# Buffer counts of the left-operand sums for the second-level products in a two-level Strassen-style fused FFN kernel

A Trainium2 kernel in Tile, reviewed for correctness before it was run.

## The reference

~~~python
import numpy as np
import jax
import jax.numpy as jnp
def _softmax(x, axis=-1):
    return jax.nn.softmax(x, axis=axis)
def _gelu(x):
    return jax.nn.gelu(x, approximate=True)
def _silu(x):
    return jax.nn.silu(x)
def _sigmoid(x):
    return jax.nn.sigmoid(x)
def _layernorm(x, axis=-1, eps=1e-05):
    m = jnp.mean(x, axis=axis, keepdims=True)
    v = jnp.var(x, axis=axis, keepdims=True)
    return (x - m) / jnp.sqrt(v + eps)
def _scatter_add(tgt, idx, src, axis=0):
    return tgt.at[idx].add(src)
def _segment_sum(src, seg, n):
    return jax.ops.segment_sum(src, seg, n)
kernel_name = 'mk_adaln_ffn_d1_seqx_r4_e95f4a'
def setup_inputs(seed: int=0):
    np.random.seed(seed)
    _w = jnp.asarray
    def _rec_inputs():
        import jax
        import jax.numpy as jnp
        _rk = jax.random.key(seed)
        x = -7.109e-05 + 0.9999 * jax.random.normal(jax.random.fold_in(_rk, 1), (64, 64, 1024), jnp.float32)
        _lenS = 64 - jax.random.randint(jax.random.fold_in(_rk, 7), (64,), 0, max(1, 64 // 4) + 1, jnp.int32)
        _lenS2 = 64 - jax.random.randint(jax.random.fold_in(_rk, 8), (64,), 0, max(1, 64 // 4) + 1, jnp.int32)
        itok_B_0_15 = jax.random.randint(jax.random.fold_in(_rk, 11), (64,), 0, 16, jnp.int32)
        return (x, itok_B_0_15)
    x, itok_B_0_15 = _rec_inputs()
    def _L0_cond_setup():
        import jax, jax.numpy as jnp
        import numpy as np
        B, C, T = (64, 64, 1024)
        S, D = (16, 64)
        key = jax.random.key(seed)
        k1, k2, k3 = jax.random.split(key, 3)
        x = jax.random.normal(k1, (B, C, T), dtype=jnp.float32)
        condition = jax.random.randint(k2, (B,), 0, S, dtype=jnp.int64)
        bound = float(np.sqrt(6.0 / C))
        weights = jax.random.uniform(k3, (S, C, D), dtype=jnp.float32, minval=-bound, maxval=bound)
        return {'x': x, 'condition': condition, 'weights': weights}
    _L0_cond_all = _L0_cond_setup()
    _L0_cond_in = {k: v for k, v in _L0_cond_all.items() if k in ('weights',)}
    del _L0_cond_all
    def _L0_ffn_setup():
        import jax, jax.numpy as jnp
        import numpy as np
        BATCH, SEQ, D = (2, 512, 1024)
        K, TOPK, RANK = (64, 16, 16)
        ALPHA = 32.0
        SCALING = ALPHA / RANK
        key = jax.random.key(seed)
        k1, k2, k3, k4 = jax.random.split(key, 4)
        x = jax.random.normal(k1, (BATCH, SEQ, D), dtype=jnp.float32)
        A = jax.random.normal(k2, (K, RANK, D), dtype=jnp.float32) * 0.02
        B = jax.random.normal(k3, (K, D, RANK), dtype=jnp.float32) * 0.02
        Wr = jax.random.normal(k4, (K, D), dtype=jnp.float32) * 0.02
        return {'x': x, 'A': A, 'B': B, 'Wr': Wr}
    _L0_ffn_all = _L0_ffn_setup()
    _L0_ffn_in = {k: v for k, v in _L0_ffn_all.items() if k in ('A', 'B', 'Wr')}
    del _L0_ffn_all
    return {'x': x, 'itok_B_0_15': itok_B_0_15, 'L0_cond_weights': _L0_cond_in['weights'], 'L0_ffn_A': _L0_ffn_in['A'], 'L0_ffn_B': _L0_ffn_in['B'], 'L0_ffn_Wr': _L0_ffn_in['Wr']}
def reference(x, itok_B_0_15, L0_cond_weights, L0_ffn_A, L0_ffn_B, L0_ffn_Wr):
    import jax
    import jax.numpy as jnp
    def _L0_cond_ref(x, condition, weights):
        import jax, jax.numpy as jnp
        import numpy as np
        B, C, T = (64, 64, 1024)
        S, D = (16, 64)
        W = weights[condition]
        return jnp.einsum('bct,bcd->bdt', x, W)
    def _L0_ffn_ref(x, A, B, Wr):
        import jax, jax.numpy as jnp
        import numpy as np
        BATCH, SEQ, D = (2, 512, 1024)
        K, TOPK, RANK = (64, 16, 16)
        ALPHA = 32.0
        SCALING = ALPHA / RANK
        prefix = x.shape[:-1]
        xf = x.reshape(-1, x.shape[-1])
        N = xf.shape[0]
        scores = xf @ Wr.T
        top_vals, top_idx = jax.lax.top_k(scores, TOPK)
        gates = jax.nn.softmax(top_vals, axis=-1)
        G = jnp.zeros((N, K), xf.dtype).at[jnp.arange(N)[:, None], top_idx].set(gates)
        h = jnp.einsum('nd,krd->nkr', xf, A)
        out = jnp.einsum('nkr,kdr->nd', h * G[:, :, None], B)
        return (out * SCALING).reshape(*prefix, -1)
    x = x + _L0_ffn_ref(_L0_cond_ref(x, itok_B_0_15, L0_cond_weights), L0_ffn_A, L0_ffn_B, L0_ffn_Wr)
    return x
_drawn_inputs = setup_inputs
def setup_inputs(seed=0):
    import zlib
    import numpy as np
    out = dict(_drawn_inputs(seed))
    spreads = {}
    factors = {}
    for name, (base, spread) in spreads.items():
        noise = np.random.default_rng([zlib.crc32(name.encode()), seed]).standard_normal(out[name].shape)
        drawn = base * np.exp(spread * noise) if base else spread * noise
        out[name] = jnp.asarray(drawn.astype(out[name].dtype))
    for name, factor in factors.items():
        out[name] = (out[name] * factor).astype(out[name].dtype)
    return out
~~~

## The kernel before

This version deadlocked:

~~~text
DeadlockException: Deadlock detected!
Tile w_st_3_1615 (needed by I-1618, InstDMACopy from kernel.py::119) is waiting for a slot of tag 'w_st' of pool 'small' (bufs=2); all of that tag's slots are held by w_st_1_267, w_st_2_1108.
Tile l_t2_1048 (needed by I-1052, InstTensorTensor from kernel.py::64) is waiting for a slot of tag 't2' of pool 'lp' (bufs=1); all of that tag's slots are held by l_t2_1010.
If the tiles on a line above must be live at the same time, raise bufs= for their tag or give some of them another tag.
  line 810, in kernel: with tile.TileContext(nc) as tc:
~~~

~~~python
from contextlib import ExitStack
import concourse.bass as bass
import concourse.tile as tile
from concourse import mybir
from concourse.bass import ds, ts
from concourse.masks import make_identity
from concourse._compat import with_exitstack
F32 = mybir.dt.float32
I32 = mybir.dt.int32
AF = mybir.ActivationFunctionType
ALU = mybir.AluOpType
PSUM = bass.MemoryType.PSUM
P = 128
BANK = 512
TOPK = 16
SCALING = 2.0
TAKEN = -3.0e38
TPG = 4
CH = 4
HN = TPG * P // 2
HALF = BANK // 2
RING = 12
KC = 16
@with_exitstack
def kernel_body(
    ctx: ExitStack,
    tc: tile.TileContext,
    x: bass.AP,
    x_t: bass.AP,
    cond: bass.AP,
    cw: bass.AP,
    a_t: bass.AP,
    b_t: bass.AP,
    wr_t: bass.AP,
    out: bass.AP,
):
    nc = tc.nc
    N, T = x.shape
    B = cond.shape[1]
    C, D = N // B, cw.shape[1]
    KR = b_t.shape[0] * b_t.shape[3] * b_t.shape[2]
    K = wr_t.shape[1]
    NT = N // P
    NG = NT // TPG
    HT = T // 2
    assert 2 * C == P and C == D and KR == T and HT == BANK == CH * P and TOPK == 16
    assert 2 * K == P and NT % TPG == 0
    const = ctx.enter_context(tc.tile_pool(name="const", bufs=1))
    blocks = ctx.enter_context(tc.tile_pool(name="blocks", bufs=1))
    extra = ctx.enter_context(tc.tile_pool(name="extra", bufs=3))
    xp = ctx.enter_context(tc.tile_pool(name="xp", bufs=1))
    small = ctx.enter_context(tc.tile_pool(name="small", bufs=2))
    acc = ctx.enter_context(tc.tile_pool(name="acc", bufs=8, space=PSUM))
    ctx.enter_context(tc.manual_schedule())
    apool = ctx.enter_context(tc.tile_pool(name="apool", bufs=1, side="right"))
    first_group = ctx.enter_context(ExitStack())
    bpool = first_group.enter_context(tc.tile_pool(name="bpool", bufs=1, side="right"))
    mp0 = first_group.enter_context(tc.tile_pool(name="mp0", bufs=5, side="right"))
    rp0 = first_group.enter_context(tc.tile_pool(name="rp0", bufs=3, side="right"))
    bsum = first_group.enter_context(tc.tile_pool(name="bsum", bufs=4, side="right"))
    def add(o, a, b):
        nc.vector.tensor_tensor(o, a, b, ALU.add)
    def sub(o, a, b):
        nc.vector.tensor_tensor(o, a, b, ALU.subtract)
    xq = {}
    def load_x(g: int, i: int, j: int, queue=nc.sync):
        t = xq[g, i, j] = xp.tile([P, CH, HN], F32, tag=f"x{i}{j}", name=f"x_{g}_{i}{j}")
        queue.dma_start(t, x_t[g, i, j])
    def load_block(name, src, r, c, pool, parts=1):
        t = pool.tile(src.shape[2:], F32, name=name)
        for k in range(parts):
            s = ts(k, CH // parts)
            nc.sync.dma_start(t[:, s, :], src[r, c][:, s, :])
        return t
    cond_b = const.tile([P, B], I32)
    load_x(0, 0, 0, nc.scalar)
    a11 = load_block("a11", a_t, 0, 0, apool, 2)
    nc.scalar.dma_start(cond_b, cond.to_broadcast([P, B]))
    load_x(0, 1, 0)
    a21 = load_block("a21", a_t, 1, 0, apool)
    load_x(0, 0, 1)
    load_x(0, 1, 1)
    a12 = load_block("a12", a_t, 0, 1, apool)
    wr_sb = bpool.tile([P, 2 * CH, K], F32, name="wr_sb")
    nc.sync.dma_start(wr_sb, wr_t.rearrange("(c p) k -> p c k", p=P))
    a22 = load_block("a22", a_t, 1, 1, apool)
    b12 = load_block("b12", b_t, 0, 1, bpool)
    b22 = load_block("b22", b_t, 1, 1, bpool)
    b11 = load_block("b11", b_t, 0, 0, bpool)
    b21 = load_block("b21", b_t, 1, 0, bpool)
    row_i = const.tile([P, 1], I32)
    nc.gpsimd.iota(row_i, [[0, 1]], base=0, channel_multiplier=1)
    row = const.tile([P, 1], F32)
    nc.vector.tensor_copy(row[:C], row_i[:C])
    nc.vector.tensor_scalar(row[C:], row_i[C:], float(C), None, ALU.subtract)
    idx = const.tile([P, NT], I32)
    for j in range(2):
        h = slice(j * C, (j + 1) * C)
        nc.vector.tensor_scalar(
            idx[h],
            cond_b[h].rearrange("p (n j) -> p n j", j=2)[:, :, j],
            float(C),
            row[h],
            ALU.mult,
            ALU.add,
        )
    ident = const.tile([P, P], F32)
    make_identity(nc, ident)
    idle = acc.tile([P, P], F32, tag="acc", name="idle")
    for _ in range(10):
        nc.tensor.matmul(idle, lhsT=ident, rhs=ident, start=True, stop=True)
    two_i = bpool.tile([P, K], F32, name="two_i")
    nc.vector.tensor_tensor(two_i, ident[:, 0:K], ident[:, K:P], ALU.add)
    ws = {}
    def gather(g: int):
        w_st = small.tile([P, TPG, D], F32, tag="w_st", name=f"w_st_{g}")
        for i in range(TPG):
            n = g * TPG + i
            nc.gpsimd.indirect_dma_start(
                out=w_st[:, i, :],
                out_offset=None,
                in_=cw,
                in_offset=bass.IndirectOffsetOnAxis(ap=idx[:, n : n + 1], axis=0),
            )
        ws[g] = w_st
    gather(0)
    hb = {
        (i, j): blocks.tile([P, CH, HN], F32, name=f"hb{i}{j}") for i in range(2) for j in range(2)
    }
    gg = blocks.tile([P, TPG * P], F32, name="gg")
    def scores_t(st):
        g = st["g"]
        s = acc.tile([P, 2, HN], F32, tag="acc", name=f"st_{g}")
        for h in range(2):
            for c in range(2 * CH):
                e = slice((c % 2) * K, (c % 2 + 1) * K)
                nc.tensor.matmul(
                    s[e, h, :],
                    lhsT=wr_sb[:, c, :],
                    rhs=xq[g, c // CH, h][:, c % CH, :],
                    start=(h == 0 and c < 2),
                    stop=(c >= 2 * CH - 2),
                    skip_group_check=True,
                )
        st_sb = bpool.tile([P, 2 * HN], F32, tag="st_sb", name=f"st_sb_{g}")
        nc.scalar.copy(st_sb, s.rearrange("p h n -> p (h n)"))
        st["st"] = st_sb
    def turn(st):
        g = st["g"]
        sp = acc.tile([P, TPG, K], F32, tag="acc", name=f"sp_{g}")
        for i in range(TPG):
            nc.tensor.matmul(
                sp[:, i, :], lhsT=st["st"][:, ts(i, P)], rhs=two_i, start=True, stop=True
            )
        zr = bpool.tile([P, TPG, K], F32, tag="zr", name=f"zr_{g}")
        nc.scalar.copy(zr, sp)
        st["zr"] = zr
    def scores(st):
        g = st["g"]
        sw = acc.tile([P, TPG, K], F32, tag="acc", name=f"sw_{g}")
        for i in range(TPG):
            for j in range(2):
                r = slice(j * C, (j + 1) * C)
                if "zr" in st:
                    nc.tensor.matmul(
                        sw[r, i, :],
                        lhsT=ws[g][r, i, :],
                        rhs=st["zr"][r, i, :],
                        start=True,
                        stop=True,
                    )
                    continue
                for k in range(2):
                    nc.tensor.matmul(
                        sw[r, i, ts(k, K // 2)].rearrange("p (d k) -> p d k", d=2),
                        lhsT=ws[g][r, i, :],
                        rhs=halves(st["z"][i // 2, k])[r, i % 2, :, HALF:],
                        start=True,
                        stop=True,
                    )
        scs = small.tile([P, TPG, K], F32, tag="sc", name=f"sc_{g}", bufs=1)
        nc.scalar.copy(scs, sw)
        st["sc"] = scs
    def route_top(st):
        g, scs = st["g"], st["sc"]
        top = small.tile([P, TPG, 16], F32, tag="tops", name=f"tops_{g}", bufs=1)
        neg = small.tile([P, TPG], F32, tag="negs", name=f"negs_{g}", bufs=1)
        e = small.tile([P, TPG, K], F32, tag="es", name=f"es_{g}", bufs=1)
        total = small.tile([P, TPG], F32, tag="totals", name=f"totals_{g}", bufs=1)
        inv = small.tile([P, TPG], F32, tag="invs", name=f"invs_{g}", bufs=1)
        for i in range(TPG):
            nc.vector.max(top[:, i, 0:8], scs[:, i, :])
        nc.vector.tensor_scalar(neg, top[:, :, 0], -1.0, None, ALU.mult)
        st.update(top=top, neg=neg, e=e, total=total, inv=inv)
    def exps(st, *tiles):
        for i in tiles:
            nc.scalar.activation(
                st["e"][:, i, :],
                st["sc"][:, i, :],
                AF.Exp,
                bias=st["neg"][:, i : i + 1],
                scale=1.0,
            )
    def rest(st, *tiles):
        g, top, e, total, inv = (st[k] for k in ("g", "top", "e", "total", "inv"))
        for i in tiles:
            left = small.tile([P, K], F32, tag="left", name=f"left_{g}_{i}", bufs=1)
            left2 = small.tile([P, K], F32, tag="left2", name=f"left2_{g}_{i}", bufs=1)
            nc.vector.match_replace(
                out=left,
                in_to_replace=top[:, i, 0:8],
                in_values=st["sc"][:, i, :],
                imm_value=TAKEN,
            )
            nc.vector.max(top[:, i, 8:16], left)
            nc.vector.match_replace(
                out=left2, in_to_replace=top[:, i, 8:16], in_values=left, imm_value=TAKEN
            )
            nc.vector.scalar_tensor_tensor(
                e[:, i, :],
                left2,
                TAKEN,
                e[:, i, :],
                ALU.is_le,
                ALU.mult,
                accum_out=total[:, i : i + 1],
            )
            if i + 1 == TPG:
                nc.vector.reciprocal(inv, total)
                nc.vector.tensor_scalar(inv, inv, SCALING, None, ALU.mult)
    def scaled(st):
        st["g2"] = []
        for i in range(TPG):
            g2 = small.tile([P, 2, K], F32, tag=f"g2_{i}", name=f"g2_{st['g']}_{i}", bufs=1)
            nc.scalar.activation(
                g2,
                st["e"][:, i, :].unsqueeze(1).to_broadcast([P, 2, K]),
                AF.Copy,
                scale=st["inv"][:, i : i + 1],
            )
            st["g2"].append(g2)
    def gates(st):
        gp = acc.tile([P, TPG, P], F32, tag="acc", name=f"gp_{st['g']}")
        for i in range(TPG):
            nc.tensor.transpose(gp[:, i, :], st["g2"][i].rearrange("p a k -> p (a k)"), ident)
        nc.scalar.copy(gg.rearrange("p (i n) -> p i n", n=P), gp)
    def halves(m):
        return m.rearrange("p s (d k) -> p s d k", d=2)
    def gated(st, i, j):
        g, z = st["g"], st["z"].pop((i, j))
        zp = [acc.tile([P, CH, 2, D], F32, tag="acc", name=f"zp_{g}_{i}{j}_{b}") for b in range(2)]
        for c in range(CH):
            for s in range(2):
                for b in range(2):
                    r = slice(b * C, (b + 1) * C)
                    for e in range(2):
                        nc.tensor.matmul(
                            zp[b][e * D : (e + 1) * D, c, s, :],
                            lhsT=halves(z)[r, s, c // 2, ds(c % 2 * P + e * D, D)],
                            rhs=ws[g][r, 2 * i + s, :],
                            start=True,
                            stop=True,
                        )
        def tokens(t):
            return t.rearrange("p c (s b d) -> p c s b d", s=2, b=2)
        g_ij = tokens(gg[:, ts(i, HN)].unsqueeze(1).to_broadcast([P, CH, HN]))
        for b in range(2):
            nc.vector.tensor_tensor(
                tokens(hb[j, i])[:, :, :, b, :], zp[b], g_ij[:, :, :, b, :], ALU.mult
            )
    def left_sums(l):
        l11, l12, l21, l22 = l[0, 0], l[1, 0], l[0, 1], l[1, 1]
        ops = {"p1": l11, "p2": l12, "p4": l22}
        def tile_of(p):
            ops[p] = extra.tile([P, CH, HN], F32, tag="ex", name=f"sum_{p}")
            return ops[p]
        def s3():
            sub(l21, l11, l21)
            ops["p7"] = l21
        def s2():
            sub(tile_of("p6"), l22, ops["p7"])
        def s1():
            add(tile_of("p5"), ops["p6"], l11)
        def s4():
            sub(tile_of("p3"), l12, ops["p6"])
        def s1_s2():
            add(tile_of("p5"), l21, l22)
            sub(tile_of("p6"), ops["p5"], l11)
        return ops, {"s1": s1, "s2": s2, "s3": s3, "s4": s4, "s1_s2": s1_s2}
    LEAVES = ("p1", "p2", "p3", "p6", "p4", "p7", "p5")
    STAY = ("p1", "p2", "p3", "p5")
    RAW = ("p1", "p2", "p3")
    ORDER = {
        "h": ("p1", "p2", "p4", "p6", "p7", "p5", "p3"),
        "o": ("p1", "p7", "p4", "p6", "p5", "p2", "p3"),
    }
    FIRST = {
        "h": ("p1", "p2", "p5", "p6", "p7", "p4", "p3"),
        "o": ("p1", "p7", "p6", "p2", "p5", "p4", "p3"),
    }
    WIDTH = {"h": HALF + KC, "o": HALF}
    def quads(t, w):
        return [[t[:, 2 * i : 2 * i + 2, ts(j, w)] for j in range(2)] for i in range(2)]
    leaf_d = {}
    for k in "ho":
        for j in ORDER[k]:
            for p in LEAVES:
                if k == "o" or p not in STAY:
                    leaf_d[k, j, p] = tc.dram_tile([P, 2, WIDTH[k]], F32, name=f"{k}_{j}_{p}")
    for j, (r, c) in {"p1": (0, 0), "p2": (1, 0), "p3": (1, 1)}.items():
        (q11, _), (q21, q22) = quads(b_t[r, c], HALF)
        leaf_d.update({("o", j, "p1"): q11, ("o", j, "p2"): q21, ("o", j, "p3"): q22})
    def leaf_steps(k, j, block, pool):
        (q11, q12), (q21, q22) = quads(block, WIDTH[k])
        made = {}
        def staged(name):
            t = pool.tile([P, 2 * (HALF + KC)], F32, tag="leaf", name=name)
            return t[:, : 2 * WIDTH[k]].rearrange("p (c k) -> p c k", c=2)
        def raw():
            for t, p in ((q11, "p1"), (q21, "p2"), (q22, "p3")):
                nc.sync.dma_start(leaf_d[k, j, p], t)
        def step(op_, p, a, b):
            def f():
                made[p] = staged(f"{k}s_{j}_{p}")
                op_(made[p], *(made[v] if isinstance(v, str) else v for v in (a, b)))
                nc.sync.dma_start(leaf_d[k, j, p], made[p])
            return f
        if k == "o":
            steps = [
                step(sub, "p5", q12, q11),
                step(sub, "p6", q22, "p5"),
                step(sub, "p4", q21, "p6"),
                step(sub, "p7", q22, q12),
            ]
            return steps if j in RAW else [raw] + steps
        stay.update({(k, j, "p1"): q11, (k, j, "p2"): q21, (k, j, "p3"): q22, (k, j, "p5"): q12})
        return [
            step(sub, "p7", q22, q12),
            lambda: sub(q12, q12, q11),
            step(sub, "p6", q22, q12),
            step(sub, "p4", q21, "p6"),
        ]
    parents, to_fetch, ring, stay = [], [], [], {}
    def order_of_use():
        for n in range(len(parents) + 1):
            for p in LEAVES:
                m = n - 1 if p in ("p3", "p4") else n
                if 0 <= m < len(parents):
                    par = parents[m]
                    if par["level"] == 2 and (par["kind"] == "o" or p not in STAY):
                        to_fetch.append((par["kind"], par["j"], p))
    def fetch():
        if to_fetch:
            key = to_fetch.pop(0)
            t = pools["bp"].tile([P, 2 * (HALF + KC)], F32, tag="b", name="l{}_{}_{}".format(*key))
            t = t[:, : 2 * WIDTH[key[0]]].rearrange("p (c k) -> p c k", c=2)
            nc.sync.dma_start(t, leaf_d[key])
            ring.append((key, t))
    def weights(k, j, p):
        if (k, j, p) in stay:
            return stay[k, j, p]
        key, t = ring.pop(0)
        assert key == (k, j, p)
        return t
    pools = {"mp": mp0, "rp": rp0}
    def parent(kind, st, j, level, left, whole, done):
        g = st["g"]
        par = {"kind": kind, "g": g, "j": j, "level": level, "done": done}
        width = WIDTH[kind] if g > 1 else HALF
        def begin():
            name = f"m_{g}_{kind}_{j}"
            if g and kind == "h":
                m = pools["zp"].tile([P, 2, 2 * (HALF + KC)], F32, tag="z", name=name)
            else:
                m = pools["mp"].tile([P, 2, BANK], F32, tag="m", name=name)
            v = halves(m)[:, :, :, :width]
            par.update(m=m, v=v, q=[[v[:, i, k, :] for k in range(2)] for i in range(2)])
            par.update(bank={}, val={}, width=width)
        def whole_w(c):
            w = whole[j][:, c, :]
            return w.rearrange("p (d k) -> p d k", d=2)[:, :, :HALF] if kind == "h" else w
        def half(s):
            par["bank"][s] = acc.tile([P, BANK], F32, tag="acc", name=f"{kind}_{g}_{j}_{s}")
            for c in range(CH):
                piece(s, c)
            copy_out(s)
        def copy_out(s):
            b = par["bank"][s].rearrange("p (d k) -> p d k", d=2)
            nc.scalar.copy(par["v"][:, s, :, :], b)
        def piece(s, c):
            nc.tensor.matmul(
                par["bank"][s],
                lhsT=left()[j][:, c, ts(s, P)],
                rhs=whole_w(c),
                start=c == 0,
                stop=c == CH - 1,
                skip_group_check=True,
            )
        def both():
            for s in range(2):
                par["bank"][s] = acc.tile([P, BANK], F32, tag="acc", name=f"{kind}_{g}_{j}_{s}")
            for c in range(CH):
                for s in range(2):
                    piece(s, c)
            for s in range(2):
                copy_out(s)
        def prepare():
            lp = pools["lp"]
            t1, t2, t3, t4 = (
                lp.tile([P, 2, P], F32, tag=n, name=f"l_{n}", bufs=1 if n == "t2" else 2)
                for n in ("t1", "t2", "t3", "t4")
            )
            (l11, l21), (l12, l22) = quads(left()[j], P)
            add(t1, l21, l22)
            sub(t2, t1, l11)
            sub(t3, l11, l21)
            sub(t4, l12, t2)
            par["leaf"] = dict(p1=l11, p2=l12, p3=t4, p4=l22, p5=t1, p6=t2, p7=t3)
        def mm(bank, p, first):
            w, v = weights(kind, j, p), par["leaf"][p]
            for c in range(2):
                nc.tensor.matmul(
                    bank,
                    lhsT=v[:, c, :],
                    rhs=w[:, c, :width],
                    start=first and c == 0,
                    stop=c == 1,
                    skip_group_check=True,
                )
            if (kind, j, p) not in stay:
                fetch()
        par.update(begin=begin, half=half, both=both, prepare=prepare, mm=mm)
        return par
    def run(par, before, after, hooks):
        two = par and par["level"] == 2
        tail = before and before["level"] == 2
        def bank(n):
            par["bank"][n] = acc.tile(
                [P, par["width"]],
                F32,
                tag="acc",
                name=f"{par['kind']}_{par['g']}_{par['j']}_{n}",
            )
            return par["bank"][n]
        def copied(n):
            lt = pools["lt"].tile(
                [P, HALF + KC], F32, tag=n, name=f"l_{n}", bufs=2 if n == "a" else 1
            )
            par["val"][n] = lt[:, : par["width"]]
            nc.scalar.copy(par["val"][n], par["bank"]["x"])
        def part(pr, i, j, n, v):
            add(pr["q"][i][j], pr["bank"][n], pr["val"][v])
        def third():
            before["mm"](before["bank"]["x"], "p3", False)
            nc.scalar.copy(before["q"][0][1], before["bank"]["x"])
        def fourth():
            before["mm"](before["bank"]["w"], "p4", False)
            part(before, 1, 0, "w", "a")
        if par:
            par["begin"]()
        if two:
            par["mm"](bank("x"), "p1", True)
            copied("r1")
            par["mm"](bank("y"), "p2", True)
            part(par, 0, 0, "y", "r1")
        elif par and hooks["both"]:
            par["both"]()
        elif par:
            par["half"](0)
        if tail:
            third()
        if two:
            par["mm"](par["bank"]["x"], "p6", False)
            copied("a")
        if tail:
            fourth()
        for f in hooks["mid"]:
            f()
        if after and after["level"] == 2:
            after["prepare"]()
        for f in hooks["late"]:
            f()
        if two:
            par["mm"](bank("w"), "p7", True)
            par["mm"](par["bank"]["x"], "p5", False)
            copied("b")
            part(par, 1, 1, "w", "b")
        elif par and not hooks["both"]:
            par["half"](1)
        if before:
            before["done"](before["m"], before["v"])
        for f in hooks["end"]:
            f()
    def finish(par, st):
        o, q = st["os"][0, 1], par["q"]
        for s, k, v in ((0, 0, q[0][0]), (1, 1, q[1][1]), (0, 1, par["val"]["b"]), (1, 0, par["val"]["a"])):
            add(o[:, s, ts(k, HALF)], o[:, s, ts(k, HALF)], v)
        z = acc.tile([P, HALF], F32, tag="acc", name="last_z")
        for s, k, p, b, queue in ((0, 1, "p3", z, nc.sync), (1, 0, "p4", par["bank"]["w"], nc.scalar)):
            par["mm"](b, p, p == "p3")
            add(o[:, s, ts(k, HALF)], b, o[:, s, ts(k, HALF)])
            queue.dma_start(out[ts(st["g"] * TPG + s, P), ts(1, BANK)], o[:, s, :])
    def z_parents(st, order, levels, whole):
        st["z"] = {}
        held, m_, v_ = set(), {}, {}
        def acc_to(a, b):
            add(v_[a], v_[a], v_[b])
        def done(j):
            def f(m, v):
                m_[j], v_[j] = m, v
                held.add(j)
                if j == "p2":
                    acc_to("p2", "p1")
                    st["z"][0, 0] = m
                elif j == "p6":
                    acc_to("p1", "p6")
                elif j == "p3":
                    acc_to("p1", "p3")
                    st["z"][0, 1] = m_["p1"]
                if j == "p7":
                    assert "p6" in held
                    acc_to("p7", "p1")
                if {"p7", "p4"} <= held and (1, 0) not in held:
                    held.add((1, 0))
                    acc_to("p4", "p7")
                    st["z"][1, 0] = m_["p4"]
                if {"p7", "p4", "p5"} <= held and (1, 1) not in held:
                    held.add((1, 1))
                    acc_to("p7", "p5")
                    st["z"][1, 1] = m_["p7"]
                    acc_to("p1", "p5")
            return f
        return [
            parent("h", st, j, n, lambda: st["x_ops"], whole, done(j))
            for j, n in zip(order, levels)
        ]
    def load_res(st, *quarters):
        g = st["g"]
        st.setdefault("os", {})
        for i, j in quarters:
            o = st["os"][i, j] = pools["rp"].tile([P, 2, BANK], F32, tag="o", name=f"o_{g}_{i}{j}")
            nc.sync.dma_start(
                o,
                x[ds((g * TPG + 2 * i) * P, 2 * P), ts(j, BANK)].rearrange("(s p) t -> p s t", p=P),
            )
    def o_parents(st, order, levels, whole):
        g = st["g"]
        m_ = {}
        def into(i, j, t, last=False):
            o = st["os"][i, j]
            add(o, o, t)
            if last:
                nc.sync.dma_start(
                    out[ds((g * TPG + 2 * i) * P, 2 * P), ts(j, BANK)].rearrange(
                        "(s p) t -> p s t", p=P
                    ),
                    o,
                )
        def late():
            if {"p2", "p5", "p4"} <= m_.keys():
                into(0, 1, m_["p5"])
        def done(j):
            def f(m, v):
                m_[j] = m
                if j == "p1":
                    into(0, 0, m)
                elif j == "p2":
                    into(0, 0, m, True)
                    late()
                elif j == "p6":
                    add(m_["p1"], m_["p1"], m)
                    into(1, 0, m_["p1"], {"p7", "p4"} <= m_.keys())
                elif j == "p4":
                    into(1, 0, m, {"p7", "p6"} <= m_.keys())
                    late()
                elif j == "p7":
                    into(1, 1, m)
                    into(1, 0, m, {"p4", "p6"} <= m_.keys())
                elif j == "p5":
                    assert {"p6", "p7"} <= m_.keys()
                    add(m, m, m_["p1"])
                    into(1, 1, m, True)
                    late()
                else:
                    into(0, 1, m, True)
            return f
        return [
            parent("o", st, j, n, lambda: st["h_ops"], whole, done(j))
            for j, n in zip(order, levels)
        ]
    at2 = apool.tile([P, CH, 2 * (HALF + KC)], F32, name="at2")
    at3 = apool.tile([P, CH, 2 * (HALF + KC)], F32, name="at3")
    at4 = apool.tile([P, CH, 2 * (HALF + KC)], F32, name="at4")
    ar = {"p1": a11, "p2": a21, "p3": a22, "p4": at4, "p5": a12, "p6": at2, "p7": at3}
    bt2 = bpool.tile([P, CH, BANK], F32, name="bt2")
    bt3 = bpool.tile([P, CH, BANK], F32, name="bt3")
    br = {"p1": b11, "p2": b21, "p3": b22, "p4": b21, "p5": b12, "p6": bt2, "p7": bt3}
    sts = [{"g": g} for g in range(NG)]
    for k, g in (
        [("h", 0), ("o", 0), ("h", 1)]
        + [(k, n) for g in range(2, NG) for k, n in (("h", g), ("o", g - 1))]
        + [("o", NG - 1)]
    ):
        st = sts[g]
        order = (ORDER if g else FIRST)[k]
        st[k] = len(parents)
        if k == "h":
            lv = {0: (1,) * 7, 1: (1, 1, 2, 2, 2, 2, 2)}.get(g, (2,) * 7)
            parents += z_parents(st, order, lv, ar)
        else:
            parents += o_parents(st, order, (2,) * 7 if g else (1,) * 7, br)
    order_of_use()
    hooks = [{"mid": [], "late": [], "end": [], "both": False} for _ in parents + [None]]
    hooks[0]["both"] = True
    def at(n, when, f, *args):
        hooks[n][when].append(lambda: f(*args))
    def x_operands(st):
        l = {(i, j): xq[st["g"], i, j] for i in range(2) for j in range(2)}
        st["x_ops"], st["x_sums"] = left_sums(l)
    def h_operands(st):
        st["h_ops"], st["h_sums"] = left_sums(hb)
    def sums(st, which, *steps):
        for s in steps:
            st[which][s]()
    def a_sums(which):
        t1, t2, t3, t4 = a12, at2, at3, at4
        if which == 1:
            sub(t1, a12, a11)
        elif which == 2:
            sub(t2, a22, t1)
        elif which == 3:
            sub(t3, t2, a11)
        else:
            sub(t4, a21, t2)
    def b_sums(which):
        if which == 1:
            sub(b12, b12, b11)
        elif which == 2:
            sub(bt2, b22, b12)
        elif which == 3:
            sub(bt3, bt2, b11)
        else:
            sub(b21, b21, bt2)
    def steps_of(lst, n):
        for _ in range(n):
            if lst:
                lst.pop(0)()
    b_steps = [
        f for j in ("p2", "p1", "p3", "p5", "p6", "p7", "p4") for f in leaf_steps("o", j, br[j], bsum)
    ]
    a_steps = [f for j in ("p5", "p6", "p7", "p4", "p3") for f in leaf_steps("h", j, ar[j], bsum)]
    late_steps = []
    def a_leaf(j):
        late_steps.extend(leaf_steps("h", j, ar[j], pools["al"]))
    def second_level():
        first_group.close()
        for n, b in (("bp", RING), ("lp", 2), ("lt", 2), ("zp", 6), ("mp", 3), ("rp", 4), ("al", 2)):
            pools[n] = ctx.enter_context(tc.tile_pool(name=n, bufs=b, reuse_waits="tile"))
    def fetches(n):
        for _ in range(n):
            fetch()
    st, nxt = sts[0], sts[1]
    h, o = st["h"], st["o"]
    x_operands(st)
    a_sums(1)
    sums(st, "x_sums", "s1_s2")
    a_sums(2)
    at(h + 1, "mid", a_sums, 3)
    at(h + 1, "end", scores_t, st)
    at(h + 1, "end", sums, st, "x_sums", "s3")
    at(h + 2, "mid", turn, st)
    at(h + 2, "mid", a_sums, 4)
    at(h + 2, "end", scores, st)
    at(h + 3, "mid", route_top, st)
    at(h + 3, "mid", sums, st, "x_sums", "s4")
    at(h + 3, "end", exps, st, 0, 1, 2, 3)
    at(h + 4, "mid", rest, st, 0, 1, 2, 3)
    at(h + 4, "end", scaled, st)
    at(h + 4, "end", b_sums, 1)
    at(h + 5, "mid", gates, st)
    at(h + 5, "mid", gated, st, 0, 0)
    at(h + 5, "end", b_sums, 2)
    at(h + 6, "mid", b_sums, 3)
    at(h + 6, "end", h_operands, st)
    at(o, "mid", gated, st, 1, 0)
    at(o, "mid", sums, st, "h_sums", "s3")
    at(o, "end", gated, st, 1, 1)
    at(o, "end", sums, st, "h_sums", "s2")
    at(o + 1, "mid", gated, st, 0, 1)
    at(o + 2, "mid", sums, st, "h_sums", "s1")
    at(o + 3, "mid", sums, st, "h_sums", "s4")
    at(o + 4, "mid", b_sums, 4)
    for k, n in ((h + 4, 2), (h + 5, 5), (h + 6, 1), (o + 1, 4), (o + 3, 4), (o + 5, 4)):
        at(k, "end", steps_of, a_steps, n)
    for k, n in ((h + 6, 4), (o, 1), (o + 1, 3), (o + 2, 6), (o + 3, 3), (o + 4, 5), (o + 5, 2)):
        at(k, "end", steps_of, b_steps, n)
    at(o + 6, "mid", steps_of, b_steps, 5)
    at(o + 6, "end", steps_of, b_steps, 99)
    at(h + 1, "mid", gather, 1)
    for i, j in ((0, 0), (1, 0), (0, 1), (1, 1)):
        at(o, "end", load_x, 1, i, j)
    at(o + 2, "mid", x_operands, nxt)
    at(o + 2, "mid", scores_t, nxt)
    at(o + 3, "mid", turn, nxt)
    at(o + 3, "end", sums, nxt, "x_sums", "s3")
    at(o + 4, "mid", scores, nxt)
    at(o + 4, "end", route_top, nxt)
    at(o + 5, "mid", exps, nxt, 0, 1)
    at(o + 5, "end", exps, nxt, 2, 3)
    at(o + 6, "late", rest, nxt, 0)
    st = nxt
    h, o = st["h"], st["o"]
    at(h + 0, "mid", fetches, 5)
    at(h + 0, "end", fetches, 5)
    at(h + 1, "mid", fetches, RING - 10)
    for n in range(3):
        at(h + n, "late", rest, st, n + 1)
    at(h + 3, "mid", scaled, st)
    at(h + 3, "end", gates, st)
    at(h + 6, "mid", gated, st, 0, 0)
    at(h + 6, "mid", gated, st, 1, 0)
    at(h + 8, "mid", gated, st, 1, 1)
    at(h + 8, "mid", gated, st, 0, 1)
    at(h + 2, "end", a_leaf, "p1")
    at(h + 3, "mid", a_leaf, "p2")
    for n in range(8):
        at(h + 3 + n // 2, ("late", "end")[n % 2], steps_of, late_steps, 1)
    for st in sts[2:]:
        n = st["h"] + 7
        last = st["g"] + 1 == NG
        at(n + 1, "mid", scores, st)
        at(n + 1, "late", route_top, st)
        at(n + 2, "mid", exps, st, 0, 1)
        at(n + 2, "end", exps, st, 2, 3)
        for i in range(TPG):
            at(n + (3 + i // 2 if last else 4 + i), ("late", "end")[last and i % 2], rest, st, i)
        at(n + (5 if last else 8), "mid", scaled, st)
        at(n + (5 if last else 8), "late", gates, st)
        m = n + (5 if last else 8)
        at(m, "end", gated, st, 0, 0)
        at(m, "end", gated, st, 1, 0)
        m = n + (7 if last else 9)
        at(m, "mid", gated, st, 1, 1)
        at(m, "mid", gated, st, 0, 1)
    QUARTERS = ((1, 0), (1, 1), (0, 0), (0, 1))
    for st in sts:
        g, h, o = st["g"], st["h"], st["o"]
        if not g:
            at(h + 2, "mid", load_res, st, (0, 0), (1, 1), (1, 0))
            at(o + 5, "mid", load_res, st, (0, 1))
        else:
            if g > 1:
                at(h - 1, "mid", x_operands, st)
                at(h + 1, "mid" if g == 2 else "late", sums, st, "x_sums", "s3")
            at(h + 1, "end", sums, st, "x_sums", "s2")
            at(h + 2, "end", sums, st, "x_sums", "s1")
            at(h + 3, "end", sums, st, "x_sums", "s4")
            at(o - 2, "end", h_operands, st)
            at(o - 1, "end", sums, st, "h_sums", "s3")
            at(o + 0, "end", sums, st, "h_sums", "s2")
            at(o + 1, "end", sums, st, "h_sums", "s1")
            at(o + 2, "end", sums, st, "h_sums", "s4")
            for k, q in enumerate(QUARTERS):
                at(o - 2 + k if g + 1 == NG else o - 4, "mid", load_res, st, q)
            if g + 1 < NG:
                at(h + 3, "mid", gather, g + 1)
                at(h + 3, "end", load_x, g + 1, 0, 0)
                at(h + 4, "end", load_x, g + 1, 1, 0)
                at(h + 5, "mid", load_x, g + 1, 1, 1)
                at(h + 6, "mid", load_x, g + 1, 0, 1)
    for n, par in enumerate(parents):
        if n == sts[1]["h"]:
            second_level()
        after = parents[n + 1] if n + 1 < len(parents) else None
        run(par, parents[n - 1] if n else None, after, hooks[n])
    finish(parents[-1], sts[-1])
_OUT = (64, 64, 1024)
def kernel(x, itok_B_0_15, L0_cond_weights, L0_ffn_A, L0_ffn_B, L0_ffn_Wr):
    import numpy as np
    import concourse.bacc as bacc
    from concourse.bass_utils import run_bass_kernel_spmd
    B, C, T = x.shape
    K, R, _ = L0_ffn_A.shape
    rows = np.asarray(x).reshape(B * C, T)
    def in_blocks(*ts_):
        parts = [t.reshape(2, CH, P, 2, 2, -1).transpose(0, 3, 2, 1, 4, 5) for t in ts_]
        return np.concatenate(parts, -1).reshape(2, 2, P, CH, -1)
    laid = {
        "x": rows,
        "x_t": rows.reshape(-1, 2, HN, 2, CH, P).transpose(0, 3, 1, 5, 4, 2),
        "cond": np.asarray(itok_B_0_15).reshape(1, B),
        "cw": np.asarray(L0_cond_weights).reshape(-1, L0_cond_weights.shape[2]),
        "a_t": in_blocks(
            np.asarray(L0_ffn_A).transpose(2, 1, 0).reshape(T, R * K), np.asarray(L0_ffn_Wr).T
        ),
        "b_t": in_blocks(np.asarray(L0_ffn_B).transpose(2, 0, 1).reshape(R * K, T)),
        "wr_t": np.asarray(L0_ffn_Wr).T,
    }
    nc = bacc.Bacc("TRN2", target_bir_lowering=False, num_devices=1)
    arrays, args = {}, []
    for name, a in laid.items():
        a = np.ascontiguousarray(a)
        arrays[f"in_{name}_dram"] = a
        args.append(
            nc.dram_tensor(
                f"in_{name}_dram", a.shape, mybir.dt.from_np(a.dtype), kind="ExternalInput"
            ).ap()
        )
    out = nc.dram_tensor("out_dram", (B * C, T), F32, kind="ExternalOutput").ap()
    with tile.TileContext(nc) as tc:
        kernel_body(tc, *args, out)
    r = run_bass_kernel_spmd(nc, [arrays], core_ids=[0])
    return r.results[0]["out_dram"].reshape(_OUT)
~~~

## The change

The kernel computes the conditional projection, the top-16 routing and the low-rank FFN as blocked seven-product matrix multiplications. From group 1 on, a second level of the same scheme runs on pools that replace those of the first group. `prepare()` builds the four left-hand sums `t1` to `t4` of the next product while the current one is still on the tensor engine. The change gives all four sums the two buffers of pool `lp`, so that the sums of two consecutive products can be live together and the reported wait on tag `t2` goes away.

~~~diff
--- before.py
+++ after.py
@@ -406,9 +406,9 @@
                 copy_out(s)
         def prepare():
             lp = pools["lp"]
             t1, t2, t3, t4 = (
-                lp.tile([P, 2, P], F32, tag=n, name=f"l_{n}", bufs=1 if n == "t2" else 2)
+                lp.tile([P, 2, P], F32, tag=n, name=f"l_{n}")
                 for n in ("t1", "t2", "t3", "t4")
             )
             (l11, l21), (l12, l22) = quads(left()[j], P)
             add(t1, l21, l22)
~~~

## The check

The check is the build for the chip, then a run in the instruction-level simulator with its race detector on. The run must end, and the outputs must be finite and agree with the reference within bounds. The ways it can end:

A. it passes
B. a data race: two accesses to the same memory (SBUF, PSUM or DRAM) that nothing orders, a PSUM bank conflict among them
C. a semaphore race: a wait that different increments can meet, or an increment or clear that is not ordered with a wait and can change what the wait sees
D. deadlock or hang: instructions wait on each other for ever, whether the build finds the cycle, the simulator stops, or the run times out
E. NaN or inf turns up in an output or on the way
F. wrong values: finite, but they differ from the reference by more than the check allows
G. a read of memory that was never written or still holds another tile's data, or an access out of bounds
H. the build refuses the kernel: no space, an operand or instruction that the hardware rules do not allow, or a check of the builder such as low-precision accumulation
I. the chip stops the program with an error

## The review, before the run

**Space, the main effect of the edit.** A `[P, 2, P]` fp32 tile takes 1024 B per partition. Dropping `bufs=1 if n == "t2" else 2` grows `lp` from 7168 to 8192 B. The rest, per partition:

- `const`: 256 + 32 + 32 + 128 + 512 = 960.
- `blocks`: four `hb` of 4096 plus `gg` 2048 = 18432.
- `extra`: 3 × 4096 = 12288.
- `xp`: 4 × 4096 = 16384.
- `small`: `w_st` 2048, `sc` 1024, `es` 1024, four `g2` 2048, `tops` 256, `left` and `left2` 512, three padded vectors 96 = 7008.
- `apool`: the last dimension is 2 × (256 + 16) = 544, so each block is 4 × 544 × 4 = 8704. Seven blocks (`a11`, `a21`, `a12`, `a22`, `at2`, `at3`, `at4`) = 60928.

These pools live to the end and total 116000 B.

The first group adds `bpool` 54528, `mp0` 20480, `rp0` 12288 and `bsum` 8704 = 96000. The peak there is 212000.

After `first_group.close()`, `second_level()` opens:

- `bp`: 12 × 2176 = 26112.
- `lt`: 4 × 1088 = 4352.
- `zp`: 6 × 4352 = 26112.
- `mp`: 3 × 4096 = 12288.
- `rp`: 4 × 4096 = 16384.
- `al`: 2 × 2176 = 4352.
- `lp`: now 8192.

That is 97792, and with the persistent pools 213792 B. The Trainium skill's SBUF page gives 224 KiB active less a 16 KiB descriptor scratch on trn2, about 208 KiB, or 212992 B. The old version stood at 212768, with 224 B spare. The new one is 800 B over. The last left-hand pools would run into `apool`, which is held on the right until the kernel ends. No other buffer count was lowered to pay for the extra slot. The single `t2` buffer and the uneven `lt` counts look like the result of exactly this limit.

**Slots and deadlock.** The old report needs care. In `run`, `par["mm"](..., "p6", False)`, the last reader of `t2`, comes before `after["prepare"]()`. One `t2` buffer is therefore not a cycle by itself in program order. The first such wait is in the preparation of parent 17, behind p6 of parent 16. That product also needs the first ring fetch.

Fetches on `nc.sync` at `h + 0, "mid"` precede the store of the last `rp0` residual, which `before["done"]` issues later in the same run. A ring slot laid over that residual would wait for a store behind it on the same queue. The fifth slot in ascending order covers 63776 to 65952, and `rp0` begins at 64768. Whether they meet depends on how slots are handed out. The edit does not move `bp`, so if that is the cause a deadlock remains.

The `w_st_3` wait looks secondary. `gather(3)` is in run 24, and the last `gated` of group 1 is in run 22. The GpSimd queue merely ran ahead.

**Checked and found safe.**
- The other left sums: `t4` is read by p3 one run later, so it needs its two buffers and has them. `t1` and `t3` are read by p5 and p7 after the next `prepare`, and also have two.
- Ring order: `order_of_use` follows p6(n), p4(n-1), p7(n), and `weights` asserts the key. `bufs` does not change it.
- In-place weight sums: `sub(q12, q12, q11)` runs after the last whole-block use of each block.
- PSUM: `acc` has eight one-bank slots. `start=first and c == 0` opens each bank once, and p6 and p5 accumulate on `x` after its copy-out. That matches the zero-region rule on the skill's PSUM page.
- Scores: halves on partitions 0–63 and 64–127 lie in different quadrants, so `start=(h == 0 and c < 2)` clears each once.
- Numerics: fp32 throughout, with exponentials shifted by the maximum.

**Least trusted place:** the pool list in `second_level()` against `lp` with eight full slots.

Chances: A 0.18, B 0.02, C 0.01, D 0.20, E 0.01, F 0.03, G 0.02, H 0.52, I 0.01.

Forecast: H

## The result

The version was refused by the build.

~~~text
ValueError: Not enough space for pool "al" with 4.25 kb per partition, max_allocated=0 in MemoryType.SB. There was 3.3125 kb per partition left
  Pool allocated at kernel.py:658
  line 811, in kernel: kernel_body(tc, *args, out)
~~~

## The repair

A later version passed the same check. Against the failing version:

~~~diff
--- before.py
+++ after.py
@@ -19,7 +19,7 @@
 CH = 4
 HN = TPG * P // 2
 HALF = BANK // 2
-RING = 12
+RING = 13
 KC = 16
 @with_exitstack
 def kernel_body(
@@ -310,11 +310,13 @@
     for j, (r, c) in {"p1": (0, 0), "p2": (1, 0), "p3": (1, 1)}.items():
         (q11, _), (q21, q22) = quads(b_t[r, c], HALF)
         leaf_d.update({("o", j, "p1"): q11, ("o", j, "p2"): q21, ("o", j, "p3"): q22})
-    def leaf_steps(k, j, block, pool):
+    def leaf_steps(k, j, block, pool, tag="leaf"):
         (q11, q12), (q21, q22) = quads(block, WIDTH[k])
         made = {}
         def staged(name):
-            t = pool.tile([P, 2 * (HALF + KC)], F32, tag="leaf", name=name)
+            if tag == "z":
+                return pool.tile([P, 2, 2 * (HALF + KC)], F32, tag=tag, name=name)[:, :, : WIDTH[k]]
+            t = pool.tile([P, 2 * (HALF + KC)], F32, tag=tag, name=name)
             return t[:, : 2 * WIDTH[k]].rearrange("p (c k) -> p c k", c=2)
         def raw():
             for t, p in ((q11, "p1"), (q21, "p2"), (q22, "p3")):
@@ -467,6 +469,8 @@
             par["both"]()
         elif par:
             par["half"](0)
+        if before and not tail:
+            before["done"](before["m"], before["v"])
         if tail:
             third()
         if two:
@@ -487,7 +491,7 @@
             part(par, 1, 1, "w", "b")
         elif par and not hooks["both"]:
             par["half"](1)
-        if before:
+        if tail:
             before["done"](before["m"], before["v"])
         for f in hooks["end"]:
             f()
@@ -651,10 +655,10 @@
     a_steps = [f for j in ("p5", "p6", "p7", "p4", "p3") for f in leaf_steps("h", j, ar[j], bsum)]
     late_steps = []
     def a_leaf(j):
-        late_steps.extend(leaf_steps("h", j, ar[j], pools["al"]))
+        late_steps.extend(leaf_steps("h", j, ar[j], pools["zp"], "z"))
     def second_level():
         first_group.close()
-        for n, b in (("bp", RING), ("lp", 2), ("lt", 2), ("zp", 6), ("mp", 3), ("rp", 4), ("al", 2)):
+        for n, b in (("bp", RING), ("lp", 2), ("lt", 2), ("zp", 6), ("mp", 3), ("rp", 4)):
             pools[n] = ctx.enter_context(tc.tile_pool(name=n, bufs=b, reuse_waits="tile"))
     def fetches(n):
         for _ in range(n):
@@ -712,7 +716,7 @@
     h, o = st["h"], st["o"]
     at(h + 0, "mid", fetches, 5)
     at(h + 0, "end", fetches, 5)
-    at(h + 1, "mid", fetches, RING - 10)
+    at(h + 1, "end", fetches, RING - 10)
     for n in range(3):
         at(h + n, "late", rest, st, n + 1)
     at(h + 3, "mid", scaled, st)
@@ -721,10 +725,11 @@
     at(h + 6, "mid", gated, st, 1, 0)
     at(h + 8, "mid", gated, st, 1, 1)
     at(h + 8, "mid", gated, st, 0, 1)
-    at(h + 2, "end", a_leaf, "p1")
-    at(h + 3, "mid", a_leaf, "p2")
-    for n in range(8):
-        at(h + 3 + n // 2, ("late", "end")[n % 2], steps_of, late_steps, 1)
+    at(h + 1, "mid", a_leaf, "p1")
+    at(h + 2, "mid", a_leaf, "p2")
+    for n in (1, 2):
+        at(h + n, "mid" if n == 1 else "late", steps_of, late_steps, 2)
+        at(h + n, "end", steps_of, late_steps, 2)
     for st in sts[2:]:
         n = st["h"] + 7
         last = st["g"] + 1 == NG
~~~

## Which parts matter

Each of these was run through the same check:

- the repair without its part at lines 22 to 22 (from `RING = 12`) of the failing version: passed the check
- the repair without its part at lines 490 to 490 (from `if before:`) of the failing version: deadlocked ("DeadlockException: Deadlock detected! / Tile w_st_3_1634 (needed by I-1637, InstDMACopy from kernel.py::119) is waiting for a slot of tag 'w_st' of pool 'small' (bufs=2); all of that tag's slots are held by w_st_1_267, w_st_2_1147. / Tile hs_p2_p7_1092 (needed by I-1093, InstTensorTensor from kernel.py::64) is waiting for a slot of tag 'z' of pool 'zp' (bufs=6); all of that tag's slots are held by hs_p1_p4_1054, hs_p1_p6_1051, hs_p1_p7_1021, m_1_h_p1_971, m_1_h_p2_1014, m_1_h_p4_1059.")
- the repair without its part at lines 715 to 727 (from `at(h + 1, "mid", fetches, RING - 10)`) of the failing version: produced NaN or inf ("NonfiniteError: h_p1_p6_165 has 69632 nan elements, 100%")
- only the part of the repair at lines 22 to 22 (from `RING = 12`) of the failing version: was refused by the build, as before
- only the part of the repair at lines 313 to 313 (from `def leaf_steps(k, j, block, pool):`) of the failing version: was refused by the build, as before
- only the part of the repair at lines 715 to 727 (from `at(h + 1, "mid", fetches, RING - 10)`) of the failing version: was refused by the build, as before

## Why

**The fault.** The changed line in `prepare()` is `lp.tile([P, 2, P], F32, tag=n, name=f"l_{n}")`. It drops `bufs=1 if n == "t2" else 2`, so tag `t2` now takes the pool's two slots.

One such tile is 2 × 128 × 4 = 1024 B per partition. `lp` therefore grows from 7168 B to 8192 B.

`second_level()` opens `bp`, `lp`, `lt`, `zp`, `mp`, `rp` and `al` in that order. Pool `al` comes last, so it is named although `lp` grew. It needs two tiles of 2 × 272 × 4 = 2176 B, which is 4352 B, the message's 4.25 kb.

The tool found 3.3125 kb left, which is 3392 B, so the build was 960 B short. Without the extra `t2` slot 4416 B would have been left, and `al` would have fitted with 64 B to spare. That agrees with the earlier version, which got past allocation and then deadlocked.

**What removes it.** The repair keeps `lp` as changed and takes `("al", 2)` out of the pool list. `a_leaf` now uses `pools["zp"], "z"`, and the `tag == "z"` branch of `staged` shapes its tiles as `zp` slots. This is a cure: 4352 B are no longer asked for, and staging shares six slots that already existed. No run isolates this group. The three single parts that were run alone (line 22, line 313, lines 715 to 727) all leave `("al", 2)` in place, and all were refused as before.

`RING = 13` has nothing to do with the refusal. It costs 2176 B more, and the repair passed without it.

**Other faults that the refusal hid.** Lines 715 to 727 concern values. Counting `order_of_use`, the steps for runs 16 to 20 contribute 2 + 3 + 3 + 3 + 3 = 14 leaves, so `h_p1_p6` is the fifteenth fetch.
- With `RING = 13` it is issued in run 16 (`h + 2`), after p7. With 12 it is issued in run 17, after p6.
- The old schedule stores that leaf only at `h + 4`, "late", run 18.
- The fetch thus reads a DRAM tile that nothing has written. The run without this part reported `h_p1_p6_165` all NaN. That run had 13; for 12 this is a count from the code, not run.
- The repair stores the leaf at `h + 1`, "end", run 15.

The two `done` edits belong together. With line 490 left as `if before:`, a level-1 parent's `done` runs twice, and the second call again comes late. In that run:
- The holders come first in code: `m_1_h_p1` (run 14), `m_1_h_p2` and the three `hs_p1_*` tiles (run 15), and `m_1_h_p4` (run 16).
- The waiter `hs_p2_p7` comes after them, in run 16, "late", and waits for their `z` slots.
- The stores that would free the `hs_p1_*` tiles stand on `nc.sync` behind the fetches of run 14.
- This fits a fetch whose slot lies over a group-0 residual and which waits for a store behind it on that queue. The messages show neither addresses nor queues.

**Not settled.** Nothing shows whether two `t2` slots matter to the first deadlock. In code, p6 of one parent precedes the next `prepare()`. Putting `bufs=1` back for `t2` would restore the space, but that version is the one that deadlocked.

## On a chip

The build refuses, so no program reaches a chip. The limit is real, not a checker's scruple: the Trainium skill's SBUF page gives about 208 KiB per partition usable on trn2 once the DMA descriptor scratch is set aside, and these pools ask for more. What an overlap with that scratch or with `apool` would do was not run.

## The review in hindsight

The review was right, and the deciding step was adding up every pool that is live after `first_group.close()` and comparing the sum with the usable partition. It saw that a single extra 1024 B slot crossed the limit and that the last pools would be the ones refused.

Its figures are 160 B off. It put the old version at 224 B spare and the new one at "800 B over", while the tool's numbers give 64 B and 960 B. Nothing shown accounts for the difference, and with a margin this thin the conclusion held only because the slot was larger than either spare.

There is one gap beyond the letter. "Ring order: `order_of_use` follows p6(n), p4(n-1), p7(n), and `weights` asserts the key" was filed as safe, and as a statement of the order it is right. The assert proves which leaf is used, not that the leaf was stored before it was fetched. Setting the hooks `a_leaf` and `steps_of, late_steps` at `h + 2` to `h + 6` against the fifteenth fetch would have shown `h_p1_p6` read before its store. The NaN run confirms that for `RING = 13`.

Its doubt about fetches queued ahead of the last residual store agrees with the deadlock that returns when `done` is left late.

## What to carry to other kernels

When a slot is added to cure a deadlock, add up every pool that is live at that point, per partition, before looking at the schedule; the refused pool is the first one that no longer fits, which need not be the one that grew. Check too that the tag named as full really closes a cycle: if its last reader precedes the next writer in code, that slot alone makes no cycle in code order, and the waits further upstream need a look. Where data is staged through DRAM, compare the trip of each store with the trip of the prefetch that reads it, since deepening the ring moves the fetch earlier.
